# LayerNorm cross-attention with 16 heads, GELU output projection and residual

A Trainium2 kernel in raw Bass, and a series of changes to it. Each change is traced through the code, then its result is given.

Each of 32 batches passes through four steps, one per unit of four heads, and `all_batches` runs the batches from -1 to `B` so that normalisation of the next batch, attention of this one and the output of the previous one overlap. PE, Act and DVE walk the entry lists `FIRST[s]` and `SECOND`, Pool walks `FIRST[s]` alone, and SP issues the tile, restack, residual and store DMAs. Most float32 products are made from float32r high and low halves, split off by Act (high) and by DVE or Pool (low). Four PSUM banks hold scores, two hold the attention output, and two `gen` banks are shared in the order of `GEN`. Inside the batches, ordering between engines comes from counting semaphores whose targets are computed from the batch, unit and entry indices.

## The reference

~~~python
import numpy as np
import jax
import jax.numpy as jnp
def _softmax(x, axis=-1):
    return jax.nn.softmax(x, axis=axis)
def _gelu(x):
    return jax.nn.gelu(x, approximate=True)
def _silu(x):
    return jax.nn.silu(x)
def _sigmoid(x):
    return jax.nn.sigmoid(x)
def _layernorm(x, axis=-1, eps=1e-05):
    m = jnp.mean(x, axis=axis, keepdims=True)
    v = jnp.var(x, axis=axis, keepdims=True)
    return (x - m) / jnp.sqrt(v + eps)
def _scatter_add(tgt, idx, src, axis=0):
    return tgt.at[idx].add(src)
def _segment_sum(src, seg, n):
    return jax.ops.segment_sum(src, seg, n)
kernel_name = 'mk_xattn_seq_d1_seqx_r2_8ccbed'
def setup_inputs(seed: int=0):
    np.random.seed(seed)
    _w = jnp.asarray
    def _rec_inputs():
        import jax
        import jax.numpy as jnp
        _rk = jax.random.key(seed)
        x = -0.0002928 + 1 * jax.random.normal(jax.random.fold_in(_rk, 1), (32, 512, 512), jnp.float32)
        _lenS = 512 - jax.random.randint(jax.random.fold_in(_rk, 7), (32,), 0, max(1, 512 // 4) + 1, jnp.int32)
        _lenS2 = 512 - jax.random.randint(jax.random.fold_in(_rk, 8), (32,), 0, max(1, 512 // 4) + 1, jnp.int32)
        _ctx_1024P = jax.random.normal(jax.random.fold_in(_rk, 11), (32, 16, 512), jnp.float32)
        _ctx_1024c = jax.random.dirichlet(jax.random.fold_in(_rk, 511), 0.3 * jnp.ones((16,), jnp.float32), (32, 512))
        _ctx_1024t = jnp.einsum('bsk,bkd->bsd', _ctx_1024c, _ctx_1024P)
        _ctx_1024t = _ctx_1024t * jax.lax.rsqrt(jnp.mean(jnp.square(_ctx_1024t)) + 1e-12) * 0.953939
        ctx_1024 = 2.81802e-05 + 1.00001 * (_ctx_1024t + 0.3 * jax.random.normal(jax.random.fold_in(_rk, 611), (32, 512, 512), jnp.float32))
        return (x, ctx_1024)
    x, ctx_1024 = _rec_inputs()
    def _L0_xattn_setup():
        import jax, jax.numpy as jnp
        import numpy as np
        D_Q = 512
        D_KV = 512
        D_ATTN = 512
        NUM_HEADS = 16
        D_HEAD = D_ATTN // NUM_HEADS
        def layer_norm(x, gamma, beta, eps=1e-05):
            mu = jnp.mean(x, axis=-1, keepdims=True)
            var = jnp.var(x, axis=-1, keepdims=True)
            return (x - mu) * jax.lax.rsqrt(var + eps) * gamma + beta
        key = jax.random.key(seed)
        ks = jax.random.split(key, 10)
        B, N_q, N_kv = (4, 512, 2048)
        s_q = 1.0 / np.sqrt(D_Q)
        s_kv = 1.0 / np.sqrt(D_KV)
        s_a = 1.0 / np.sqrt(D_ATTN)
        return {'q': jax.random.normal(ks[0], (B, N_q, D_Q), jnp.float32), 'kv': jax.random.normal(ks[1], (B, N_kv, D_KV), jnp.float32), 'q_norm_g': jnp.ones((D_Q,), jnp.float32), 'q_norm_b': jnp.zeros((D_Q,), jnp.float32), 'kv_norm_g': jnp.ones((D_KV,), jnp.float32), 'kv_norm_b': jnp.zeros((D_KV,), jnp.float32), 'Wq': jax.random.normal(ks[2], (D_Q, D_ATTN), jnp.float32) * s_q, 'Wk': jax.random.normal(ks[3], (D_KV, D_ATTN), jnp.float32) * s_kv, 'Wv': jax.random.normal(ks[4], (D_KV, D_ATTN), jnp.float32) * s_kv, 'Wo': jax.random.normal(ks[5], (D_ATTN, D_Q), jnp.float32) * s_a, 'bo': jnp.zeros((D_Q,), jnp.float32)}
    _L0_xattn_all = _L0_xattn_setup()
    _L0_xattn_in = {k: v for k, v in _L0_xattn_all.items() if k in ('q_norm_g', 'q_norm_b', 'kv_norm_g', 'kv_norm_b', 'Wq', 'Wk', 'Wv', 'Wo', 'bo')}
    del _L0_xattn_all
    return {'x': x, 'ctx_1024': ctx_1024, 'L0_xattn_q_norm_g': _L0_xattn_in['q_norm_g'], 'L0_xattn_q_norm_b': _L0_xattn_in['q_norm_b'], 'L0_xattn_kv_norm_g': _L0_xattn_in['kv_norm_g'], 'L0_xattn_kv_norm_b': _L0_xattn_in['kv_norm_b'], 'L0_xattn_Wq': _L0_xattn_in['Wq'], 'L0_xattn_Wk': _L0_xattn_in['Wk'], 'L0_xattn_Wv': _L0_xattn_in['Wv'], 'L0_xattn_Wo': _L0_xattn_in['Wo'], 'L0_xattn_bo': _L0_xattn_in['bo']}
def reference(x, ctx_1024, L0_xattn_q_norm_g, L0_xattn_q_norm_b, L0_xattn_kv_norm_g, L0_xattn_kv_norm_b, L0_xattn_Wq, L0_xattn_Wk, L0_xattn_Wv, L0_xattn_Wo, L0_xattn_bo):
    import jax
    import jax.numpy as jnp
    def _L0_xattn_ref(q, kv, q_norm_g, q_norm_b, kv_norm_g, kv_norm_b, Wq, Wk, Wv, Wo, bo):
        import jax, jax.numpy as jnp
        import numpy as np
        D_Q = 512
        D_KV = 512
        D_ATTN = 512
        NUM_HEADS = 16
        D_HEAD = D_ATTN // NUM_HEADS
        def layer_norm(x, gamma, beta, eps=1e-05):
            mu = jnp.mean(x, axis=-1, keepdims=True)
            var = jnp.var(x, axis=-1, keepdims=True)
            return (x - mu) * jax.lax.rsqrt(var + eps) * gamma + beta
        B, N_q, _ = q.shape
        N_kv = kv.shape[1]
        qn = layer_norm(q, q_norm_g, q_norm_b)
        kvn = layer_norm(kv, kv_norm_g, kv_norm_b)
        Q = (qn @ Wq).reshape(B, N_q, NUM_HEADS, D_HEAD).transpose(0, 2, 1, 3)
        K = (kvn @ Wk).reshape(B, N_kv, NUM_HEADS, D_HEAD).transpose(0, 2, 1, 3)
        V = (kvn @ Wv).reshape(B, N_kv, NUM_HEADS, D_HEAD).transpose(0, 2, 1, 3)
        scores = jnp.einsum('bhqd,bhkd->bhqk', Q, K) / jnp.sqrt(jnp.float32(D_HEAD))
        attn = jax.nn.softmax(scores, axis=-1)
        ctx = jnp.einsum('bhqk,bhkd->bhqd', attn, V)
        ctx = ctx.transpose(0, 2, 1, 3).reshape(B, N_q, D_ATTN)
        out = q + jax.nn.gelu(ctx @ Wo + bo, approximate=False)
        return out
    x = _L0_xattn_ref(x, ctx_1024, L0_xattn_q_norm_g, L0_xattn_q_norm_b, L0_xattn_kv_norm_g, L0_xattn_kv_norm_b, L0_xattn_Wq, L0_xattn_Wk, L0_xattn_Wv, L0_xattn_Wo, L0_xattn_bo)
    return x
_drawn_inputs = setup_inputs
def setup_inputs(seed=0):
    import zlib
    import numpy as np
    out = dict(_drawn_inputs(seed))
    spreads = {'L0_xattn_q_norm_g': (1.0, 0.6),
     'L0_xattn_q_norm_b': (0.0, 0.76),
     'L0_xattn_kv_norm_g': (1.0, 0.2),
     'L0_xattn_kv_norm_b': (0.0, 0.1),
     'L0_xattn_bo': (0.0, 0.1)}
    factors = {}
    for name, (base, spread) in spreads.items():
        noise = np.random.default_rng([zlib.crc32(name.encode()), seed]).standard_normal(out[name].shape)
        drawn = base * np.exp(spread * noise) if base else spread * noise
        out[name] = jnp.asarray(drawn.astype(out[name].dtype))
    for name, factor in factors.items():
        out[name] = (out[name] * factor).astype(out[name].dtype)
    return out
~~~

## The kernel

This version passes the check below.

~~~python
from contextlib import ExitStack
import concourse.bass as bass
from concourse import mybir
ALU = mybir.AluOpType
ACT = mybir.ActivationFunctionType
AX_X = mybir.AxisListType.X
F32 = mybir.dt.float32
F32R = mybir.dt.float32r
P = 128
D = 512
NC = D // P
HEADS = 16
DH = D // HEADS
HU = P // DH
NU = HEADS // HU
KROWS = 3 * DH
SROW = KROWS
SCALE = float(DH) ** -0.5
EPS = 1e-5
NSLOT = 5
TILE_SLOT = [3, 4, 0, 1, 2, 3, 4, 0]
FIRST = [
    [("st", 0), ("c", 0), ("v", 0), ("st", 1), ("pv", 0), ("v", 1), ("split", 0), ("st", 2), ("pv", 1), ("v", 2),
     ("st", 3), ("pv", 2), ("v", 3)],
    [("st", 0), ("c", 0), ("o", 0), ("st", 1), ("pv", 0), ("o", 1), ("gelu", 0), ("st", 2), ("pv", 1), ("o", 2),
     ("st", 3), ("pv", 2), ("o", 3), ("gelu", 2), ("split", 0)],
    [("ln", 0), ("ln", 1), ("c", 0), ("split", 0), ("ln", 2), ("st", 0), ("x", 0), ("ln", 3), ("x", 1), ("ln", 4),
     ("st", 1), ("pv", 0), ("x", 2), ("x", 3), ("ln", 5), ("x", 4), ("st", 2), ("pv", 1), ("ln", 6), ("x", 5),
     ("st", 3), ("ln", 7), ("x", 6), ("ln", 8), ("x", 7), ("pv", 2)],
    [("st", 0), ("c", 0), ("st", 1), ("pv", 0), ("split", 0), ("st", 2), ("pv", 1), ("st", 3), ("pv", 2)],
]
SECOND = [("s", 0), ("q", 0), ("pv", 3), ("s", 1), ("q", 1), ("q", 2), ("s", 2), ("k", 0), ("s", 3), ("k", 1),
          ("m", 0), ("k", 2), ("z", 0)]
GEN = []
for _s in range(NU):
    for _kind, _n in FIRST[_s]:
        if _kind == "v":
            GEN.append(("v", 0, _n, NC))
        if _kind == "o":
            GEN.append(("o", -1, _n, NC))
        if _kind == "x":
            GEN.append(("x", 1, _n, 2 * NC))
    for _kind, _off in (("q", 2), ("k", 2), ("m", 1), ("z", 0)):
        GEN.append((_kind, (_s + _off) // NU, (_s + _off) % NU, NU))
assert len(GEN) % 2 == 0
def build(nc, x, ctx_in, q_g, q_b, kv_g, kv_b, wq, wk, wv, wo, bo, out):
    B = x.shape[0]
    with ExitStack() as es:
        def sb(name, shape, dt=F32):
            return es.enter_context(nc.sbuf_tensor(name, shape, dt))
        def ps(name):
            return es.enter_context(nc.psum_tensor(name, [P, D], F32))
        def sem(name):
            return es.enter_context(nc.semaphore(name))
        w_hl = {n: sb(f"w_{n}", [P, 2, NC, D], F32R) for n in "qkvo"}
        q_stack = sb("q_stack", [P, 2, HU, D], F32R)
        k_stack = sb("k_stack", [P, 2, HU, D], F32R)
        q_nat = sb("q_nat", [P, 2, D], F32R)
        k_nat = sb("k_nat", [P, 2, D], F32R)
        xt = {"x": sb("xT", [P, 2, NC, D], F32R), "c": sb("cT", [P, 2, NC, D], F32R)}
        v_sb = sb("v_sb", [P, NC, D])
        probs = sb("probs", [P, NC, HU, D])
        ctx_hl = sb("ctx_hl", [P, 2, NU, D], F32R)
        ctx_n = sb("ctx_n", [P, D])
        tok = sb("tok", [P, NSLOT, D])
        rows = sb("rows", [P, D], F32R)
        ident = sb("ident", [P, P])
        ones = sb("ones", [P, DH])
        maxes = sb("maxes", [P, 2, HU * NC])
        stats = sb("stats", [P, 2, 6])
        moments = sb("moments", [P, 2, 2])
        var_eps = sb("var_eps", [P, 8])
        rstd = sb("rstd", [P, 8])
        minus_half = sb("minus_half", [P, 1])
        bias_q = sb("bias_q", [P, NU])
        bias_k = sb("bias_k", [P, NU])
        bias_v = sb("bias_v", [P, NU])
        norm_cols = sb("norm_cols", [P, 4, NC])
        score = [ps(f"score{i}") for i in range(NC)]
        ctx_ps = [ps(f"ctx{i}") for i in range(2)]
        gen = [ps(f"gen{i}") for i in range(2)]
        full = {k: sem(f"{k}_in_psum") for k in "vomzxqk"}
        free = {k: sem(f"{k}_out_of_psum") for k in "vomzxqk"}
        st_full = sem("st_full")
        s_full = sem("s_full")
        exp_done = sem("exp_done")
        max_done = sem("max_done")
        pv_done = sem("pv_done")
        q_hi = sem("q_hi")
        k_hi = sem("k_hi")
        x_hi = sem("x_hi")
        m_hi = sem("m_hi")
        q_stacked = sem("q_stacked")
        k_stacked = sem("k_stacked")
        shift_rows = sem("shift_rows")
        pool_added = sem("pool_added")
        ctx_read = sem("ctx_read")
        ctx_hi = sem("ctx_hi")
        ctx_split = sem("ctx_split")
        res_loaded = [sem(f"res_loaded{i}") for i in range(2)]
        res_added = sem("res_added")
        stored = [sem(f"stored{i}") for i in range(2)]
        tile_loaded = [sem(f"tile_loaded{i}") for i in range(8)]
        ln_stats = sem("ln_stats")
        ln_aggr = sem("ln_aggr")
        ln_var = sem("ln_var")
        ln_rstd = sem("ln_rstd")
        ln_done = sem("ln_done")
        ln_clear = sem("ln_clear")
        consts = sem("consts")
        w_loaded = sem("w_loaded")
        cols_loaded = sem("cols_loaded")
        bias_mm = sem("bias_mm")
        bias_cols = sem("bias_cols")
        bo_mm = sem("bo_mm")
        bo_row = sem("bo_row")
        bo_hi = sem("bo_hi")
        bo_lo = sem("bo_lo")
        bo_placed = sem("bo_placed")
        w_scaled = sem("w_scaled")
        w_hi = sem("w_hi")
        w_ready = sem("w_ready")
        x_v = x.rearrange("b (i p) d -> (b i) p d", p=P)
        c_v = ctx_in.rearrange("b (i p) d -> (b i) p d", p=P)
        out_v = out.rearrange("b (i p) d -> (b i) p d", p=P)
        def known(b):
            return isinstance(b, int)
        def raw(ap):
            return ap.bitcast(F32)
        def valid(b):
            return not known(b) or 0 <= b < B
        def wait(eng, s, value):
            if not known(value) or value > 0:
                eng.wait_ge(s, value)
        def wait_all(eng, *pairs):
            values = [v if known(v) else eng.snap(v) for _, v in pairs]
            for (s, _), v in zip(pairs, values):
                wait(eng, s, v)
        def unit(b, s, off):
            return b + (s + off) // NU, (s + off) % NU
        def bank_of(kind, off, n):
            return [g[:3] for g in GEN].index((kind, off, n))
        def gen_bank(eng, b, kind, off, n):
            at = bank_of(kind, off, n)
            back = at - 2
            while True:
                k2, off2, n2, per = GEN[back % len(GEN)]
                b2 = b + off2 + back // len(GEN)
                if known(b2) and b2 < 0 and back < -len(GEN) * 3:
                    break
                if valid(b2):
                    wait(eng, free[k2], b2 * per + n2 + 1)
                    break
                back -= 2
            return gen[at % 2]
        def gen_at(kind, off, n):
            return gen[bank_of(kind, off, n) % 2]
        def all_batches(eng, batch):
            batch(-1)
            batch(0)
            with eng.Fori(1, B - 1) as b:
                batch(b)
            batch(B - 1)
            batch(B)
        block = es.enter_context(nc.Block())
        @block.sync
        def _(sp):
            for n, w in enumerate((wq, wk, wv, wo)):
                sp.dma_start(probs[:, n], w.rearrange("(c p) n -> p c n", p=P)).then_inc(w_loaded, 16)
            sp.wait_ge(bo_lo, 1)
            sp.dma_start(raw(rows[SROW:SROW + 1, :]), raw(k_nat[0:1, 0, :])).then_inc(bo_placed, 16)
            sp.dma_start(raw(rows[SROW + 1:SROW + 2, :]), raw(k_nat[0:1, 1, :])).then_inc(bo_placed, 16)
            sp.wait_ge(bo_placed, 32)
            def load_tile(b, i):
                if i in (0, 1):
                    wait(sp, full["x"], 8 * (b - 1) + 6 + i)
                elif i in (2, 3):
                    wait(sp, stored[i - 2], 16 * (2 * (b - 2) + 2))
                    if not valid(b - 2) and i == 2:
                        wait(sp, full["x"], 8 * b)
                    if not valid(b - 2) and i == 3:
                        wait(sp, full["x"], 8 * (b - 1) + 4)
                elif i == 4:
                    wait(sp, res_added, 4 * (b - 1))
                    if not valid(b - 2):
                        wait(sp, full["x"], 8 * (b - 1) + 5)
                else:
                    wait(sp, full["x"], 8 * b + i - 4)
                src = x_v[NC * b + i] if i < NC else c_v[NC * b + i - NC]
                sp.dma_start(tok[:, TILE_SLOT[i], :], src).then_inc(tile_loaded[i], 16)
            def load_residual(b, i):
                sp.dma_start(tok[:, i % 2, :], x_v[NC * b + i]).then_inc(res_loaded[i % 2], 16)
            def restack(bu, u, nat, stack, parts, ready, done):
                t = NU * bu + u
                wait_all(sp, (free[ready], t + 1), (st_full, 16 * (t - 1)))
                for place, part in enumerate(parts):
                    for j in range(HU):
                        sp.dma_start(raw(stack[DH * place:DH * (place + 1), u % 2, j, :]),
                                     raw(nat[DH * j:DH * (j + 1), part, :])).then_inc(done, 16)
            def batch(b):
                for s in range(NU):
                    if s == 0 and valid(b + 1):
                        for i in range(2):
                            load_tile(b + 1, i)
                    if s == 1 and valid(b - 1):
                        for i in range(NC):
                            wait(sp, res_added, 4 * (b - 1) + i + 1)
                            sp.dma_start(out_v[NC * (b - 1) + i], tok[:, i % 2, :]).then_inc(stored[i % 2], 16)
                            if i < 2:
                                wait(sp, stored[i], 16 * (2 * (b - 1) + 1))
                                load_residual(b - 1, i + 2)
                    if s == 1 and valid(b + 1):
                        for i in range(2, 5):
                            load_tile(b + 1, i)
                    if s == 2 and valid(b + 1):
                        for i in range(5, 8):
                            load_tile(b + 1, i)
                    if s == 3 and valid(b):
                        if valid(b + 1):
                            wait(sp, full["x"], 8 * (b + 2))
                        elif known(b):
                            wait(sp, stored[0], 16 * 2 * b)
                            wait(sp, stored[1], 16 * 2 * b)
                        for i in range(2):
                            load_residual(b, i)
                    b2, u2 = unit(b, s, 2)
                    b1, u1 = unit(b, s, 1)
                    if valid(b2):
                        restack(b2, u2, q_nat, q_stack, (0, 0, 1), "q", q_stacked)
                    if valid(b1):
                        wait(sp, free["m"], NU * b1 + u1 + 1)
                        for part in range(2):
                            sp.dma_start(
                                raw(q_stack[SROW + part:SROW + part + 1, u1 % 2, :, :].rearrange(
                                    "o h (c n) -> o (h c) n", n=P)),
                                raw(rows[0:HU * NC, P * part:P * (part + 1)])).then_inc(shift_rows, 16)
                    if valid(b2):
                        restack(b2, u2, k_nat, k_stack, (0, 1, 0), "k", k_stacked)
            all_batches(sp, batch)
            for i in range(2):
                sp.wait_ge(stored[i], 16 * 2 * B)
        @block.gpsimd
        def _(pool):
            pool.memset(ident[:], 0.0).then_inc(consts, 1)
            pool.memset(ones[:], 1.0).then_inc(consts, 1)
            pool.memset(minus_half[:], -0.5).then_inc(consts, 1)
            pool.wait_ge(consts, 3)
            pool.memset(k_stack[SROW:SROW + 2, :, :, :].bitcast(F32), 1.0).then_inc(consts, 1)
            pool.wait_ge(consts, 4)
            pool.affine_select(out=ident[:], in_=ident[:], compare_op=ALU.not_equal, fill=1.0, base=0,
                               pattern=[[-1, P]], channel_multiplier=1).then_inc(consts, 1)
            def add(t, dst, src, chunks, pvs):
                wait(pool, exp_done, 16 * t + 4 * chunks)
                wait(pool, pv_done, 4 * t + pvs)
                pool.tensor_tensor(probs[:, dst], probs[:, dst], probs[:, src], ALU.add).then_inc(pool_added, 1)
            def residual(b, i):
                wait(pool, free["o"], 4 * b + i + 1)
                wait(pool, res_loaded[i % 2], 16 * (2 * b + i // 2 + 1))
                pool.tensor_tensor(tok[:, i % 2], tok[:, i % 2], tok[:, 2], ALU.add).then_inc(res_added, 1)
            def batch(b):
                for s in range(NU):
                    t = NU * b + s
                    for kind, n in FIRST[s]:
                        if kind == "pv" and n == 1 and valid(b):
                            add(t, 0, 1, 2, 1)
                        if kind == "gelu" and valid(b - 1):
                            residual(b - 1, n)
                            residual(b - 1, n + 1)
                        if kind == "ln" and n < 8 and valid(b + 1):
                            wait(pool, ln_var, 8 * (b + 1) + n + 1)
                            pool.tensor_tensor(rstd[:, n:n + 1], var_eps[:, n:n + 1], minus_half[:],
                                               ALU.pow).then_inc(ln_rstd, 1)
                        if kind == "split" and valid(unit(b, s, -1)[0]):
                            bp, u = unit(b, s, -1)
                            wait(pool, ctx_hi, NU * bp + u + 1)
                            pool.tensor_tensor(ctx_hl[:, 1, u], ctx_n[:], ctx_hl[:, 0, u].bitcast(F32),
                                               ALU.subtract).then_inc(ctx_split, 1)
                    if valid(b):
                        add(t, 2, 3, 4, 3)
                        wait(pool, pool_added, 3 * t + 2)
                        add(t, 0, 2, 4, 3)
            all_batches(pool, batch)
        @block.scalar
        def _(act):
            for n, col in enumerate((q_g, q_b, kv_g, kv_b)):
                act.dma_start(norm_cols[:, n, :], col.rearrange("(c p) -> p c", p=P),
                              allow_slow_non_contiguous=True).then_inc(cols_loaded, 16)
            act.dma_start(ctx_n[0:1, :], bo.rearrange("(a n) -> a n", a=1)).then_inc(cols_loaded, 16)
            act.wait_ge(bo_row, 1)
            act.activation(k_nat[0:1, 0, :], ctx_n[0:1, :], ACT.Identity).then_inc(bo_hi, 1)
            for n, name in enumerate("qkvo"):
                act.wait_ge(w_scaled, 4 * (n + 1))
                for c in range(NC):
                    act.activation(w_hl[name][:, 0, c, :], probs[:, n, c, :], ACT.Identity).then_inc(w_hi, 1)
            def batch(b):
                for s in range(NU):
                    t = NU * b + s
                    for kind, n in FIRST[s]:
                        if kind == "st" and valid(b):
                            if n == 0:
                                wait(act, full["z"], t)
                            for j in range(HU):
                                wait(act, st_full, 16 * t + 4 * n + j + 1)
                                act.activation(probs[:, n, j, :], score[j][:], ACT.Exp,
                                               scale=SCALE).then_inc(exp_done, 1)
                        if kind == "v" and valid(b):
                            wait(act, full["v"], 4 * b + n + 1)
                            act.activation(v_sb[:, n, :], gen_at("v", 0, n)[:], ACT.Identity).then_inc(free["v"], 1)
                        if kind == "gelu" and valid(b - 1):
                            for i in (n, n + 1):
                                wait(act, full["o"], 4 * (b - 1) + i + 1)
                                wait(act, res_added, 4 * (b - 1) + i)
                                if i == 0 and known(b) and b - 1 < B - 1:
                                    pass
                                act.activation(tok[:, 2, :], gen_at("o", -1, i)[:], ACT.Gelu).then_inc(free["o"], 1)
                        if kind == "x" and valid(b + 1):
                            wait(act, full["x"], 8 * (b + 1) + n + 1)
                            act.activation(xt["x" if n < NC else "c"][:, 0, :, P * (n % NC):P * (n % NC + 1)],
                                           gen_at("x", 1, n)[:].rearrange("p (c n) -> p c n", c=NC),
                                           ACT.Identity).then_inc(x_hi, 1)
                        if kind == "split" and valid(unit(b, s, -1)[0]):
                            bp, u = unit(b, s, -1)
                            wait(act, ctx_read, NU * bp + u + 1)
                            if u == 0:
                                wait(act, full["o"], NC * b)
                            act.activation(ctx_hl[:, 0, u, :], ctx_n[:], ACT.Identity).then_inc(ctx_hi, 1)
                    b2, u2 = unit(b, s, 2)
                    b1, u1 = unit(b, s, 1)
                    for kind, n in SECOND:
                        if kind == "q" and n == 2 and valid(b2):
                            wait(act, full["q"], NU * b2 + u2 + 1)
                            wait(act, q_stacked, 16 * 12 * (NU * b2 + u2))
                            act.activation(q_nat[:, 0, :], gen_at("q", (s + 2) // NU, u2)[:], ACT.Identity,
                                           bias=bias_q[:, u2:u2 + 1]).then_inc(q_hi, 1)
                        if kind == "k" and n == 2 and valid(b2):
                            wait(act, full["k"], NU * b2 + u2 + 1)
                            wait(act, k_stacked, 16 * 12 * (NU * b2 + u2))
                            act.activation(k_nat[:, 0, :], gen_at("k", (s + 2) // NU, u2)[:], ACT.Identity,
                                           bias=bias_k[:, u2:u2 + 1]).then_inc(k_hi, 1)
                        if kind == "m" and valid(b1):
                            wait(act, full["m"], NU * b1 + u1 + 1)
                            wait(act, shift_rows, 32 * (NU * b1 + u1))
                            act.activation(rows[0:HU * NC, 0:P], gen_at("m", (s + 1) // NU, u1)[0:HU * NC, 0:P],
                                           ACT.Identity).then_inc(m_hi, 1)
            act.wait_ge(bo_placed, 32)
            act.wait_ge(bias_cols, 3)
            all_batches(act, batch)
        @block.vector
        def _(dve):
            dve.wait_ge(cols_loaded, 16 * 5)
            for n, dst in enumerate((bias_q, bias_k, bias_v)):
                dve.wait_ge(bias_mm, n + 1)
                dve.tensor_copy(dst[:], score[n][:, 0:NU]).then_inc(bias_cols, 1)
            dve.wait_ge(bo_mm, 1)
            dve.tensor_tensor(ctx_n[0:1, :], score[3][0:1, :], ctx_n[0:1, :], ALU.add).then_inc(bo_row, 1)
            dve.wait_ge(bo_hi, 1)
            dve.tensor_tensor(k_nat[0:1, 1, :], ctx_n[0:1, :], k_nat[0:1, 0, :].bitcast(F32),
                              ALU.subtract).then_inc(bo_lo, 1)
            for n, gain in enumerate((0, 2, 2, None)):
                for c in range(NC):
                    w = probs[:, n, c, :]
                    if gain is None:
                        dve.tensor_scalar(w, w, 1.0, None, ALU.mult).then_inc(w_scaled, 1)
                    else:
                        dve.tensor_scalar(w, w, norm_cols[:, gain, c:c + 1], None, ALU.mult).then_inc(w_scaled, 1)
            for n, name in enumerate("qkvo"):
                for c in range(NC):
                    dve.wait_ge(w_hi, 4 * n + c + 1)
                    dve.tensor_tensor(w_hl[name][:, 1, c, :], probs[:, n, c, :],
                                      w_hl[name][:, 0, c, :].bitcast(F32), ALU.subtract).then_inc(w_ready, 1)
            def ln_step(b, n):
                k = 8 * b + n
                if n < 8:
                    wait(dve, tile_loaded[n], 16 * (b + 1))
                    wait(dve, ln_aggr, k - 1)
                    dve.bn_stats(stats[:, n % 2, :], tok[:, TILE_SLOT[n], :]).then_inc(ln_stats, 1)
                    wait(dve, ln_stats, k + 1)
                if n == 0:
                    wait(dve, ln_done, k)
                    dve.memset(var_eps[:], 0.0).then_inc(ln_clear, 1)
                else:
                    tile = tok[:, TILE_SLOT[n - 1], :]
                    wait(dve, ln_rstd, k)
                    dve.tensor_scalar(tile, tile, moments[:, (n - 1) % 2, 0:1], rstd[:, n - 1:n], ALU.subtract,
                                      ALU.mult).then_inc(ln_done, 1)
                if n < 8:
                    dve.bn_aggr(moments[:, n % 2, :], stats[:, n % 2, :]).then_inc(ln_aggr, 1)
                    if n == 0:
                        wait(dve, ln_clear, b + 1)
                    wait(dve, ln_aggr, k + 1)
                    dve.tensor_scalar(var_eps[:, n:n + 1], moments[:, n % 2, 1:2], EPS, None,
                                      ALU.add).then_inc(ln_var, 1)
            def split_low(dst, psum, hi, hi_sem, value, done, bias=None):
                wait(dve, hi_sem, value)
                if bias is None:
                    dve.tensor_tensor(dst, psum, hi.bitcast(F32), ALU.subtract).then_inc(done, 1)
                else:
                    dve.scalar_tensor_tensor(out=dst, in0=psum, scalar=bias, in1=hi.bitcast(F32), op0=ALU.add,
                                             op1=ALU.subtract).then_inc(done, 1)
            def batch(b):
                for s in range(NU):
                    for kind, n in FIRST[s]:
                        if kind == "ln" and valid(b + 1):
                            ln_step(b + 1, n)
                        if kind == "x" and valid(b + 1):
                            src = xt["x" if n < NC else "c"]
                            cols = slice(P * (n % NC), P * (n % NC + 1))
                            split_low(src[:, 1, :, cols], gen_at("x", 1, n)[:].rearrange("p (c n) -> p c n", c=NC),
                                      src[:, 0, :, cols], x_hi, 8 * (b + 1) + n + 1, free["x"])
                        if kind == "c" and valid(unit(b, s, -1)[0]):
                            bp, u = unit(b, s, -1)
                            tp = NU * bp + u
                            wait(dve, full["z"], tp + 1)
                            wait(dve, ctx_split, tp)
                            dve.reciprocal(ctx_n[:], gen_at("z", 0, u)[:]).then_inc(free["z"], 1)
                            wait(dve, free["z"], tp + 1)
                            dve.tensor_tensor(ctx_n[:], ctx_ps[u % 2][:], ctx_n[:], ALU.mult).then_inc(ctx_read, 1)
                    b2, u2 = unit(b, s, 2)
                    b1, u1 = unit(b, s, 1)
                    t1 = NU * b1 + u1
                    for kind, n in SECOND:
                        if kind == "s" and valid(b1):
                            if n == 0:
                                wait(dve, full["m"], t1 - 1)
                            for i in range(NC):
                                wait(dve, s_full, 16 * t1 + 4 * n + i + 1)
                                dve.tensor_reduce(maxes[:, u1 % 2, 4 * n + i:4 * n + i + 1], score[i][:], AX_X,
                                                  ALU.max, negate=True).then_inc(max_done, 1)
                        if kind == "q" and n == 2 and valid(b2):
                            split_low(q_nat[:, 1, :], gen_at("q", (s + 2) // NU, u2)[:], q_nat[:, 0, :], q_hi,
                                      NU * b2 + u2 + 1, free["q"], bias_q[:, u2:u2 + 1])
                        if kind == "k" and n == 2 and valid(b2):
                            split_low(k_nat[:, 1, :], gen_at("k", (s + 2) // NU, u2)[:], k_nat[:, 0, :], k_hi,
                                      NU * b2 + u2 + 1, free["k"], bias_k[:, u2:u2 + 1])
                        if kind == "m" and valid(b1):
                            split_low(rows[0:HU * NC, P:2 * P], gen_at("m", (s + 1) // NU, u1)[0:HU * NC, 0:P],
                                      rows[0:HU * NC, 0:P], m_hi, t1 + 1, free["m"])
            all_batches(dve, batch)
        @block.tensor
        def _(pe):
            pe.wait_ge(consts, 5)
            pe.wait_ge(cols_loaded, 16 * 5)
            pe.wait_ge(w_loaded, 16 * 4)
            for n, shift in enumerate((1, 3, 3)):
                for u in range(NU):
                    for c in range(NC):
                        mm = pe.matmul(score[n][:, u:u + 1], probs[:, n, c, P * u:P * (u + 1)],
                                       norm_cols[:, shift, c:c + 1], start=(c == 0), stop=(c == NC - 1))
                mm.then_inc(bias_mm, 1)
            pe.wait_ge(bias_cols, 3)
            for u in range(NU):
                mm = pe.matmul(score[3][0:1, :], bias_v[:, u:u + 1], probs[:, 3, u, :], start=(u == 0),
                               stop=(u == NU - 1))
            mm.then_inc(bo_mm, 1)
            pe.wait_ge(w_ready, 16)
            pe.wait_ge(bo_placed, 32)
            PAIRS = ((0, 0), (0, 1), (1, 0))
            def product(bank, stat, mov, pairs, first, last):
                for n, (sp_, mp_) in enumerate(pairs):
                    for c in range(NC):
                        mm = pe.matmul(bank[:, :], stat(sp_, c), mov(mp_, c), start=(first and n == 0 and c == 0),
                                       stop=(last and n == len(pairs) - 1 and c == NC - 1))
                return mm
            def batch(b):
                for s in range(NU):
                    t = NU * b + s
                    b2, u2 = unit(b, s, 2)
                    b1, u1 = unit(b, s, 1)
                    t1, t2 = NU * b1 + u1, NU * b2 + u2
                    def pv(n):
                        wait(pe, exp_done, 16 * t + 4 * n + 4)
                        if n == 0:
                            wait(pe, ctx_read, t - 1)
                        if s == 0:
                            wait(pe, free["v"], 4 * b + n + 1)
                        for j in range(HU):
                            lo = P * s + DH * j
                            mm = pe.matmul(ctx_ps[s % 2][DH * j:DH * (j + 1), :], v_sb[:, n, lo:lo + DH],
                                           probs[:, n, j, :], start=(n == 0), stop=(n == NC - 1))
                        mm.then_inc(pv_done, 1)
                    for kind, n in FIRST[s]:
                        if kind == "st" and valid(b):
                            if n == 0:
                                wait(pe, shift_rows, 32 * (t + 1))
                            for j in range(HU):
                                if n == 0:
                                    wait(pe, max_done, 16 * t + 12 + j + 1)
                                else:
                                    wait(pe, exp_done, 16 * t + 4 * (n - 1) + j + 1)
                                pe.matmul(score[j][:, :], k_stack[0:SROW + 2, s % 2, j, P * n:P * (n + 1)],
                                          q_stack[0:SROW + 2, s % 2, j, :], start=True,
                                          stop=True).then_inc(st_full, 1)
                        if kind == "pv" and valid(b):
                            pv(n)
                        if kind == "v" and valid(b):
                            bank = gen_bank(pe, b, "v", 0, n)
                            product(bank, lambda h, c: xt["c"][:, h, c, P * n:P * (n + 1)],
                                    lambda h, c: w_hl["v"][:, h, c, :], PAIRS, True, True).then_inc(full["v"], 1)
                        if kind == "o" and valid(b - 1):
                            wait(pe, ctx_split, NU * b)
                            bank = gen_bank(pe, b, "o", -1, n)
                            product(bank, lambda h, c: ctx_hl[:, h, c, P * n:P * (n + 1)],
                                    lambda h, c: w_hl["o"][:, h, c, :], PAIRS, True, False)
                            pe.matmul(bank[:, :], k_stack[SROW:SROW + 2, 0, 0, 0:P], rows[SROW:SROW + 2, :],
                                      start=False, stop=True).then_inc(full["o"], 1)
                        if kind == "x" and valid(b + 1):
                            wait(pe, ln_done, 8 * (b + 1) + n + 1)
                            bank = gen_bank(pe, b, "x", 1, n)
                            for c in range(NC):
                                mm = pe.matmul(bank[:, P * c:P * (c + 1)],
                                               tok[:, TILE_SLOT[n], P * c:P * (c + 1)], ident[:], start=True,
                                               stop=True, is_transpose=True)
                            mm.then_inc(full["x"], 1)
                    for kind, n in SECOND:
                        if kind == "pv" and valid(b):
                            pv(n)
                        if kind == "s" and valid(b1):
                            if n == 0:
                                wait(pe, q_stacked, 16 * 12 * (t1 + 1))
                                wait(pe, k_stacked, 16 * 12 * (t1 + 1))
                            for i in range(NC):
                                if n == 0:
                                    wait(pe, exp_done, 16 * (t1 - 1) + 12 + i + 1)
                                else:
                                    wait(pe, max_done, 16 * t1 + 4 * (n - 1) + i + 1)
                                pe.matmul(score[i][:, :], q_stack[0:KROWS, u1 % 2, n, P * i:P * (i + 1)],
                                          k_stack[0:KROWS, u1 % 2, n, :], start=True, stop=True).then_inc(s_full, 1)
                        if kind in "qk" and valid(b2):
                            off = (s + 2) // NU
                            if n == 0:
                                bank = gen_bank(pe, b, kind, off, u2)
                                if u2 == 0:
                                    wait(pe, free["x"], 8 * b2 + (4 if kind == "q" else 8))
                            bank = gen_at(kind, off, u2)
                            src = xt["x" if kind == "q" else "c"]
                            mm = product(bank, lambda h, c: w_hl[kind][:, h, c, P * u2:P * (u2 + 1)],
                                         lambda h, c: src[:, h, c, :], PAIRS[n:n + 1], n == 0, n == 2)
                            if n == 2:
                                mm.then_inc(full[kind], 1)
                        if kind == "m" and valid(b1):
                            bank = gen_bank(pe, b, "m", (s + 1) // NU, u1)
                            wait(pe, max_done, 16 * (t1 + 1))
                            pe.matmul(bank[0:HU * NC, 0:P], maxes[:, u1 % 2, :], ident[:], start=True, stop=True,
                                      is_transpose=True).then_inc(full["m"], 1)
                        if kind == "z" and valid(b):
                            bank = gen_bank(pe, b, "z", 0, s)
                            wait(pe, pool_added, 3 * t + 3)
                            for j in range(HU):
                                mm = pe.matmul(bank[DH * j:DH * (j + 1), :], ones[:], probs[:, 0, j, :], start=True,
                                               stop=True)
                            mm.then_inc(full["z"], 1)
            all_batches(pe, batch)
_INS = ["x", "ctx_1024", "L0_xattn_q_norm_g", "L0_xattn_q_norm_b", "L0_xattn_kv_norm_g", "L0_xattn_kv_norm_b",
        "L0_xattn_Wq", "L0_xattn_Wk", "L0_xattn_Wv", "L0_xattn_Wo", "L0_xattn_bo"]
def kernel(**inputs):
    import numpy as np
    import concourse.bacc as bacc
    from concourse.bass_utils import run_bass_kernel_spmd
    nc = bacc.Bacc("TRN2", target_bir_lowering=False, num_devices=1)
    arrays, args = {}, []
    for name in _INS:
        a = np.ascontiguousarray(inputs[name])
        arrays[f"in_{name}"] = a
        args.append(nc.dram_tensor(f"in_{name}", a.shape, mybir.dt.from_np(a.dtype), kind="ExternalInput").ap())
    shape = arrays["in_x"].shape
    args.append(nc.dram_tensor("out_0", shape, F32, kind="ExternalOutput").ap())
    build(nc, *args)
    r = run_bass_kernel_spmd(nc, [arrays], core_ids=[0])
    return r.results[0]["out_0"]
~~~

## The check

Each version is built for the chip and then run in the instruction-level simulator with its race detector on. The run must end, and the outputs must be finite and agree with the reference within bounds. A version can fail by a data race (a PSUM bank conflict among them), a semaphore race, a deadlock, NaN or inf, wrong values, a read of memory that it has not written, or a refusal by the build. The simulator fills memory that was never written with NaN and refuses most reads of bytes that still belong to an earlier tile.

## Change 1, to the kernel above

~~~diff
--- before.py
+++ after.py
@@ -24,9 +24,9 @@
      ("st", 3), ("pv", 2), ("v", 3)],
     [("st", 0), ("c", 0), ("o", 0), ("st", 1), ("pv", 0), ("o", 1), ("gelu", 0), ("st", 2), ("pv", 1), ("o", 2),
      ("st", 3), ("pv", 2), ("o", 3), ("gelu", 2), ("split", 0)],
-    [("ln", 0), ("ln", 1), ("c", 0), ("split", 0), ("ln", 2), ("st", 0), ("x", 0), ("ln", 3), ("x", 1), ("ln", 4),
-     ("st", 1), ("pv", 0), ("x", 2), ("x", 3), ("ln", 5), ("x", 4), ("st", 2), ("pv", 1), ("ln", 6), ("x", 5),
-     ("st", 3), ("ln", 7), ("x", 6), ("ln", 8), ("x", 7), ("pv", 2)],
+    [("ln", 0), ("ln", 1), ("c", 0), ("split", 0), ("st", 0), ("x", 0), ("ln", 2), ("x", 1), ("ln", 3), ("st", 1),
+     ("pv", 0), ("x", 2), ("ln", 4), ("x", 3), ("ln", 5), ("st", 2), ("pv", 1), ("x", 4), ("ln", 6), ("x", 5),
+     ("ln", 7), ("st", 3), ("pv", 2), ("x", 6), ("x", 7)],
     [("st", 0), ("c", 0), ("st", 1), ("pv", 0), ("split", 0), ("st", 2), ("pv", 1), ("st", 3), ("pv", 2)],
 ]
 SECOND = [("s", 0), ("q", 0), ("pv", 3), ("s", 1), ("q", 1), ("q", 2), ("s", 2), ("k", 0), ("s", 3), ("k", 1),
~~~

The change reorders the `ln`, `x`, `st` and `pv` entries of `FIRST[2]`, which PE, Act, DVE and Pool walk, and the new list ends without `("ln", 8)`. Two things are to be checked: whether the entries order `st`, `pv`, `ln` and `x` so that no engines wait on each other in a circle, and whether `ln_done` reaches `8 * (b + 1) + n + 1` for every `x` entry.

PE, Act, DVE and Pool walk `FIRST[2]` in the same order. Each `st` and `pv` waits for counts raised by entries ahead of it, for `st_full` on Act, by PE in the same entry or, for `shift_rows`, by SP: `("pv", 1)` on Pool, for instance, needs the `Exp` of `("st", 1)`. `("x", n)` needs the tile normalised by `("ln", n + 1)`, and `("ln", 1)` to `("ln", 7)` each stand ahead of `("x", 0)` to `("x", 6)`. The loads of tiles 5, 6 and 7 wait for `x` 0, 1 and 2, which precede `ln` 5, 6 and 7. These entries form no circle.

`ln_done` is raised only in the `else` branch of `ln_step`, for `n` of 1 or more. The list ends its `ln` entries at 7, so a batch adds 7 counts. In `batch(-1)`, `("x", 7)` makes PE run `wait(pe, ln_done, 8 * (b + 1) + n + 1)` for 8.

PE therefore never raises `full["x"]` to 8. Act waits for that count, and DVE waits in `split_low` for `x_hi` at 8 from Act. The next `ln_done` increment lies on DVE behind that wait. DVE waits for Act, Act for PE, PE for DVE.

Verdict: it deadlocks.

Result: the version deadlocked.

~~~text
DeadlockException: Deadlock detected!
simulate(): machine quiescent with 20 timeline(s) still parked — deadlock:
  core 0 I-1042: parked on SemWait { wait: SyncWait { sync_type: semaphore, id: 104, ant_name: Some("x_in_psum"), wait_mode: sem_ge_imm, wait_value: Some(8), wait_reg: None }, receive_overhead_ns: 8 }
  core 0 I-1044: parked on DeviceAcquire { device: Engine { engine: Activation, component: WAIT_STAGE }, role: OTHER, parts: DeviceParts { mask: 65535, mode: 0 } }
  core 0 I-1046: parked on DeviceAcquire { device: Engine { engine: Activation, component: WAIT_STAGE }, role: OTHER, parts: DeviceParts { mask: 65535, mode: 0 } }
  core 0 I-1048: parked on DeviceAcquire { device: Engine { engine: Activation, component: WAIT_STAGE }, role: OTHER, parts: DeviceParts { mask: 65535, mode: 0 } }
[cut]
~~~

## Change 2, to the kernel above

~~~diff
--- before.py
+++ after.py
@@ -132,10 +132,6 @@
         def wait(eng, s, value):
             if not known(value) or value > 0:
                 eng.wait_ge(s, value)
-        def wait_all(eng, *pairs):
-            values = [v if known(v) else eng.snap(v) for _, v in pairs]
-            for (s, _), v in zip(pairs, values):
-                wait(eng, s, v)
         def unit(b, s, off):
             return b + (s + off) // NU, (s + off) % NU
         def bank_of(kind, off, n):
@@ -192,7 +188,7 @@
                 sp.dma_start(tok[:, i % 2, :], x_v[NC * b + i]).then_inc(res_loaded[i % 2], 16)
             def restack(bu, u, nat, stack, parts, ready, done):
                 t = NU * bu + u
-                wait_all(sp, (free[ready], t + 1), (st_full, 16 * (t - 1)))
+                wait(sp, free[ready], t + 1)
                 for place, part in enumerate(parts):
                     for j in range(HU):
                         sp.dma_start(raw(stack[DH * place:DH * (place + 1), u % 2, j, :]),
~~~

The change deletes `wait_all` and leaves `restack` waiting on `free[ready]` alone, without the `st_full` wait. Two things are to be checked: whether `free["q"]` at `t + 1` implies that the `st` matmuls of unit `t - 2` have finished reading the same half of `q_stack`, and whether `free["k"]` at `t + 1` implies the same for `k_stack`.

In step `s` of batch `b`, write T = 4b + s. `restack` gets t = T + 2 and overwrites rows 0 to 95 of half `u2 % 2`, the half of unit T. PE reads that half of `q_stack` in the 16 `st` matmuls of `FIRST[s]`, all issued before `("q", 2)` in `SECOND`. The Trainium skill (TensorE: Matmul & The Clock Gate) states that matmuls start and complete in program order, so `full["q"]` at t + 1 follows all 16. Act waits for it before `q_hi`, and DVE waits for `q_hi` before raising `free["q"]`. The count t + 1 implies those reads are over.

For `k_stack`, `("k", 2)` also follows `FIRST[s]` on PE, and `full["k"]`, `k_hi` and `free["k"]` form the same kind of chain at t + 1. The unit's `s` matmuls ran one step earlier. The `o` matmul reads only rows 96 and 97, which `restack` does not write.

`restack` held the sole call of `wait_all`, so no name is left undefined. Both rewrites stay ordered behind their readers.

Verdict: it passes the check.

Result: the version passed the check.

## Change 3, on top of change 2

~~~diff
--- before.py
+++ after.py
@@ -314,7 +314,7 @@
                             act.activation(xt["x" if n < NC else "c"][:, 0, :, P * (n % NC):P * (n % NC + 1)],
                                            gen_at("x", 1, n)[:].rearrange("p (c n) -> p c n", c=NC),
                                            ACT.Identity).then_inc(x_hi, 1)
-                        if kind == "split" and valid(unit(b, s, -1)[0]):
+                        if kind == "c" and valid(unit(b, s, -1)[0]):
                             bp, u = unit(b, s, -1)
                             wait(act, ctx_read, NU * bp + u + 1)
                             if u == 0:
~~~

The change moves the scalar engine's write of `ctx_hl[:, 0, u, :]` from the `split` entries of `FIRST` to the `c` entries. Two things are to be checked: whether `ctx_n` stays unchanged until Pool's `split` has read it, and whether `full["o"]` can reach `NC * b` while the scalar engine waits at `c` in `FIRST[1]`, ahead of its later `Exp` and `Gelu` work.

Inside the batches `ctx_n` is written only by DVE at `c`, behind `wait(dve, ctx_split, tp)`. Pool raises `ctx_split` after its `split` has read `ctx_n`, and Pool's read itself follows `ctx_hi` from Act. An earlier read by Act changes none of this, so `ctx_n` stays intact until Pool has read it.

In `FIRST[1]`, `c` stands second, ahead of `("o", 0)`. There `u` is 0, and Act runs `wait(act, full["o"], NC * b)`. In batch 0 that value is 0 and no wait is emitted. In batch 1 it is 4. Act has by then done the `Exp` work of units 0 to 4 and of `("st", 0)` of unit 5, so `exp_done` is 84.

PE issues `("o", 0)`, `("st", 1)`, `("pv", 0)` and `("o", 1)`, which bring `full["o"]` to 2. Its `("st", 2)` then waits for `exp_done` at 16 * 5 + 4 + 1 = 85. That count is Act's `Exp` for `("st", 1)`, behind `c`. `("o", 2)` and `("o", 3)` lie behind `("st", 2)`. Act waits for PE and PE for Act.

Verdict: it deadlocks.

Result: the version deadlocked.

~~~text
DeadlockException: Deadlock detected!
simulate(): machine quiescent with 31 timeline(s) still parked — deadlock:
  core 0 I-1354: parked on SemWait { wait: SyncWait { sync_type: semaphore, id: 101, ant_name: Some("o_in_psum"), wait_mode: sem_ge_reg, wait_value: None, wait_reg: Some("Activation_tmp_1227") }, receive_overhead_ns: 8 }
  core 0 I-1356: parked on DeviceAcquire { device: Engine { engine: Activation, component: WAIT_STAGE }, role: OTHER, parts: DeviceParts { mask: 65535, mode: 0 } }
  core 0 I-2399: parked on SemWait { wait: SyncWait { sync_type: semaphore, id: 115, ant_name: Some("s_full"), wait_mode: sem_ge_reg, wait_value: None, wait_reg: Some("DVE_tmp_2396") }, receive_overhead_ns: 7 }
[cut]
~~~

## Change 4, on top of change 2

~~~diff
--- before.py
+++ after.py
@@ -266,7 +266,7 @@
                             wait(pool, ln_var, 8 * (b + 1) + n + 1)
                             pool.tensor_tensor(rstd[:, n:n + 1], var_eps[:, n:n + 1], minus_half[:],
                                                ALU.pow).then_inc(ln_rstd, 1)
-                        if kind == "split" and valid(unit(b, s, -1)[0]):
+                        if kind == "c" and valid(unit(b, s, -1)[0]):
                             bp, u = unit(b, s, -1)
                             wait(pool, ctx_hi, NU * bp + u + 1)
                             pool.tensor_tensor(ctx_hl[:, 1, u], ctx_n[:], ctx_hl[:, 0, u].bitcast(F32),
~~~

The change moves Pool's subtraction into `ctx_hl[:, 1, u]` from the `split` entries of `FIRST` to the `c` entries, leaving the scalar engine's half at `split`. Two things are to be checked: whether `ctx_hi` can reach its value in `FIRST[1]` before Pool's `residual` calls raise `res_added`, and whether Pool's wait at `c` in `FIRST[2]` can end before its later `ln` steps run.

In batch 1 at `FIRST[1]`, `unit(b, s, -1)` is (1, 0), and Pool reaches `c` as its second entry and waits for `ctx_hi` at 5. Units 0 to 3 have raised it to 4. The fifth increment is Act's at `("split", 0)`, the last entry of the list. Ahead of it Act meets `("gelu", 0)`: `i` = 0 needs `res_added` at 0, but `i` = 1 runs `wait(act, res_added, 4 * (b - 1) + i)` for 1.

That count comes from Pool's `residual(b - 1, n)` at `("gelu", 0)`, which stands behind `c` on Pool. Pool waits for Act's `split`, Act waits for Pool's `residual`, and the circle is closed. Batch 0 escapes it because its `gelu` entries are guarded by `valid(b - 1)`.

In `FIRST[2]`, DVE's `c` follows only `("ln", 0)` and `("ln", 1)`, whose single need from Pool there is the `ln_rstd` of `("ln", 0)`, ahead of `c` on Pool. `split` is the first entry of that list on which Act acts. That wait can end before `("ln", 2)`; the circle in `FIRST[1]` stops every engine.

Verdict: it deadlocks.

Result: the version deadlocked.

~~~text
DeadlockException: Deadlock detected!
simulate(): machine quiescent with 32 timeline(s) still parked — deadlock:
  core 0 I-1377: parked on SemWait { wait: SyncWait { sync_type: semaphore, id: 132, ant_name: Some("res_added"), wait_mode: sem_ge_reg, wait_value: None, wait_reg: Some("Activation_tmp_1368") }, receive_overhead_ns: 8 }
  core 0 I-1379: parked on DeviceAcquire { device: Engine { engine: Activation, component: WAIT_STAGE }, role: OTHER, parts: DeviceParts { mask: 65535, mode: 0 } }
  core 0 I-2399: parked on SemWait { wait: SyncWait { sync_type: semaphore, id: 115, ant_name: Some("s_full"), wait_mode: sem_ge_reg, wait_value: None, wait_reg: Some("DVE_tmp_2396") }, receive_overhead_ns: 7 }
[cut]
~~~

## Change 5, to the kernel above

~~~diff
--- before.py
+++ after.py
@@ -192,7 +192,7 @@
                 sp.dma_start(tok[:, i % 2, :], x_v[NC * b + i]).then_inc(res_loaded[i % 2], 16)
             def restack(bu, u, nat, stack, parts, ready, done):
                 t = NU * bu + u
-                wait_all(sp, (free[ready], t + 1), (st_full, 16 * (t - 1)))
+                wait(sp, free[ready], t + 1)
                 for place, part in enumerate(parts):
                     for j in range(HU):
                         sp.dma_start(raw(stack[DH * place:DH * (place + 1), u % 2, j, :]),
~~~

The change makes `restack` wait on `free[ready]` only, dropping its `st_full` wait and leaving `wait_all` defined but uncalled. Two things are to be checked: whether the tensor engine's order puts every `st` read of a stack half before the product whose `free[ready]` count releases its rewrite, and whether that holds for both `q_stack` and `k_stack` across batch boundaries.

PE walks `FIRST[s]` and then `SECOND` in each step. At unit T = 4b + s, the 16 `st` matmuls read half `s % 2` of both stacks. The `q` and `k` products of unit t = T + 2 follow in `SECOND`, and `restack` rewrites the same half for t. The Trainium skill (TensorE: Matmul & The Clock Gate) says that matmuls finish in issue order. Hence `full["q"]` and `full["k"]` at t + 1, placed on the last matmul of each product, follow every `st` read of T, and the `s` reads of T, which PE issued one step earlier. Act waits for these counts before `q_hi` and `k_hi`, and DVE waits for those before raising `free[ready]`, so SP's wait for t + 1 covers the reads.

At a batch boundary the index keeps counting: batch 0, step 3 has T = 3 and rewrites half 1 for t = 5, batch 1, unit 1. In `batch(-1)` steps 2 and 3 give t = 0 and 1, for which no earlier `st` exists. Rows 96 and 97 of `k_stack`, read by `o`, lie outside the 96 rows written. The order holds for `q_stack` and `k_stack` in every batch.

Verdict: it passes the check.

Result: the version passed the check.

## Change 6, on top of change 2

~~~diff
--- before.py
+++ after.py
@@ -20,14 +20,14 @@
 NSLOT = 5
 TILE_SLOT = [3, 4, 0, 1, 2, 3, 4, 0]
 FIRST = [
-    [("st", 0), ("c", 0), ("v", 0), ("st", 1), ("pv", 0), ("v", 1), ("split", 0), ("st", 2), ("pv", 1), ("v", 2),
-     ("st", 3), ("pv", 2), ("v", 3)],
-    [("st", 0), ("c", 0), ("o", 0), ("st", 1), ("pv", 0), ("o", 1), ("gelu", 0), ("st", 2), ("pv", 1), ("o", 2),
-     ("st", 3), ("pv", 2), ("o", 3), ("gelu", 2), ("split", 0)],
-    [("ln", 0), ("ln", 1), ("c", 0), ("split", 0), ("ln", 2), ("st", 0), ("x", 0), ("ln", 3), ("x", 1), ("ln", 4),
-     ("st", 1), ("pv", 0), ("x", 2), ("x", 3), ("ln", 5), ("x", 4), ("st", 2), ("pv", 1), ("ln", 6), ("x", 5),
-     ("st", 3), ("ln", 7), ("x", 6), ("ln", 8), ("x", 7), ("pv", 2)],
-    [("st", 0), ("c", 0), ("st", 1), ("pv", 0), ("split", 0), ("st", 2), ("pv", 1), ("st", 3), ("pv", 2)],
+    [("st", 0), ("v", 0), ("st", 1), ("pv", 0), ("v", 1), ("c", 0), ("st", 2), ("pv", 1), ("v", 2), ("st", 3),
+     ("pv", 2), ("v", 3)],
+    [("st", 0), ("o", 0), ("st", 1), ("pv", 0), ("o", 1), ("gelu", 0), ("st", 2), ("pv", 1), ("o", 2), ("st", 3),
+     ("pv", 2), ("o", 3), ("gelu", 2), ("c", 0)],
+    [("ln", 0), ("ln", 1), ("st", 0), ("x", 0), ("ln", 2), ("x", 1), ("ln", 3), ("st", 1), ("pv", 0), ("x", 2),
+     ("ln", 4), ("x", 3), ("ln", 5), ("st", 2), ("pv", 1), ("x", 4), ("ln", 6), ("x", 5), ("ln", 7), ("st", 3),
+     ("pv", 2), ("x", 6), ("x", 7), ("c", 0)],
+    [("st", 0), ("st", 1), ("pv", 0), ("st", 2), ("pv", 1), ("c", 0), ("st", 3), ("pv", 2)],
 ]
 SECOND = [("s", 0), ("q", 0), ("pv", 3), ("s", 1), ("q", 1), ("q", 2), ("s", 2), ("k", 0), ("s", 3), ("k", 1),
           ("m", 0), ("k", 2), ("z", 0)]
@@ -164,8 +164,8 @@
             for n, w in enumerate((wq, wk, wv, wo)):
                 sp.dma_start(probs[:, n], w.rearrange("(c p) n -> p c n", p=P)).then_inc(w_loaded, 16)
             sp.wait_ge(bo_lo, 1)
-            sp.dma_start(raw(rows[SROW:SROW + 1, :]), raw(k_nat[0:1, 0, :])).then_inc(bo_placed, 16)
-            sp.dma_start(raw(rows[SROW + 1:SROW + 2, :]), raw(k_nat[0:1, 1, :])).then_inc(bo_placed, 16)
+            sp.dma_start(rows[SROW:SROW + 1, :], k_nat[0:1, 0, :]).then_inc(bo_placed, 16)
+            sp.dma_start(rows[SROW + 1:SROW + 2, :], k_nat[0:1, 1, :]).then_inc(bo_placed, 16)
             sp.wait_ge(bo_placed, 32)
             def load_tile(b, i):
                 if i in (0, 1):
@@ -182,10 +182,10 @@
                         wait(sp, full["x"], 8 * (b - 1) + 5)
                 else:
                     wait(sp, full["x"], 8 * b + i - 4)
-                src = x_v[NC * b + i] if i < NC else c_v[NC * b + i - NC]
+                src = x_v[b, i] if i < NC else c_v[b, i - NC]
                 sp.dma_start(tok[:, TILE_SLOT[i], :], src).then_inc(tile_loaded[i], 16)
             def load_residual(b, i):
-                sp.dma_start(tok[:, i % 2, :], x_v[NC * b + i]).then_inc(res_loaded[i % 2], 16)
+                sp.dma_start(tok[:, i % 2, :], x_v[b, i]).then_inc(res_loaded[i % 2], 16)
             def restack(bu, u, nat, stack, parts, ready, done):
                 t = NU * bu + u
                 wait(sp, free[ready], t + 1)
@@ -219,6 +219,9 @@
                             wait(sp, stored[1], 16 * 2 * b)
                         for i in range(2):
                             load_residual(b, i)
+                    if s == 3 and valid(b + 2):
+                        for i in range(2):
+                            load_tile(b + 2, i)
                     b2, u2 = unit(b, s, 2)
                     b1, u1 = unit(b, s, 1)
                     if valid(b2):
@@ -227,11 +230,13 @@
                         wait(sp, free["m"], NU * b1 + u1 + 1)
                         for part in range(2):
                             sp.dma_start(
-                                raw(q_stack[SROW + part:SROW + part + 1, u1 % 2, :, :].rearrange(
-                                    "o h (c n) -> o (h c) n", n=P)),
-                                raw(rows[0:HU * NC, P * part:P * (part + 1)])).then_inc(shift_rows, 16)
+                                q_stack[SROW + part:SROW + part + 1, u1 % 2, :, :].rearrange(
+                                    "o h (c n) -> o (h c) n", n=P),
+                                rows[0:HU * NC, P * part:P * (part + 1)]).then_inc(shift_rows, 16)
                     if valid(b2):
                         restack(b2, u2, k_nat, k_stack, (0, 1, 0), "k", k_stacked)
+            for i in range(2):
+                load_tile(0, i)
             all_batches(sp, batch)
             for i in range(2):
                 sp.wait_ge(stored[i], 16 * 2 * B)
@@ -240,7 +245,6 @@
             pool.memset(ident[:], 0.0).then_inc(consts, 1)
             pool.memset(ones[:], 1.0).then_inc(consts, 1)
             pool.memset(minus_half[:], -0.5).then_inc(consts, 1)
-            pool.wait_ge(consts, 3)
             pool.memset(k_stack[SROW:SROW + 2, :, :, :].bitcast(F32), 1.0).then_inc(consts, 1)
             pool.wait_ge(consts, 4)
             pool.affine_select(out=ident[:], in_=ident[:], compare_op=ALU.not_equal, fill=1.0, base=0,
@@ -279,8 +283,7 @@
         @block.scalar
         def _(act):
             for n, col in enumerate((q_g, q_b, kv_g, kv_b)):
-                act.dma_start(norm_cols[:, n, :], col.rearrange("(c p) -> p c", p=P),
-                              allow_slow_non_contiguous=True).then_inc(cols_loaded, 16)
+                act.dma_start(norm_cols[:, n, :], col.rearrange("(c p) -> p c", p=P)).then_inc(cols_loaded, 16)
             act.dma_start(ctx_n[0:1, :], bo.rearrange("(a n) -> a n", a=1)).then_inc(cols_loaded, 16)
             act.wait_ge(bo_row, 1)
             act.activation(k_nat[0:1, 0, :], ctx_n[0:1, :], ACT.Identity).then_inc(bo_hi, 1)
@@ -314,7 +317,7 @@
                             act.activation(xt["x" if n < NC else "c"][:, 0, :, P * (n % NC):P * (n % NC + 1)],
                                            gen_at("x", 1, n)[:].rearrange("p (c n) -> p c n", c=NC),
                                            ACT.Identity).then_inc(x_hi, 1)
-                        if kind == "split" and valid(unit(b, s, -1)[0]):
+                        if kind == "c" and valid(unit(b, s, -1)[0]):
                             bp, u = unit(b, s, -1)
                             wait(act, ctx_read, NU * bp + u + 1)
                             if u == 0:
~~~

The change reorders `FIRST` without `split` and `("ln", 8)`, moves the scalar split to `c`, adds early tile loads, indexes `x_v` and `c_v` by two subscripts, and drops several `raw` casts, a `consts` wait and a DMA flag. Two things are to be checked: whether `x_v[b, i]` names a `[P, D]` tile, and whether Pool still raises `ctx_split` for every unit.

`x_v` is rearranged to `"(b i) p d"`, 128 blocks of 128 by 512. `x_v[b, i]` therefore picks block `b` and row `i` in it, 512 values, while `tok[:, TILE_SLOT[i], :]` holds 65,536. It does not name a `[P, D]` tile. Pool raises `ctx_split` only under `kind == "split"`, and the new `FIRST` has no such entry, so that count stays 0 and DVE's later `c` waits on it could never end.

Neither is met first. `@block.sync` is the first block in `build`, and after the weight loads it issues `sp.dma_start(rows[SROW:SROW + 1, :], k_nat[0:1, 0, :])`, ahead of any call of `load_tile`. `rows` and `k_nat` are both declared `F32R`, and the `raw` bitcasts to `F32` are gone from this line.

The Trainium skill (DMA: Bandwidth & Descriptors) states that a float32r source is read as float32, so a float32r destination always casts. It adds that casting is allowed only on DMAs from GpSimd and that this is enforced at build time. This DMA is issued from SP, so the build refuses it.

Verdict: the build refuses it.

Result: the version was refused by the build.

~~~text
ValueError: only gpsimd can initiate dmas that cast (dtypes that differ, or float32r to float32r), but attempted to cast in_=AP(tensor=SBTensorHandle(name='k_nat', shape=VecI64([128, 2, 512]), dtype=dt.float32r, base_partition=0, manual_sbuf_range=None, manual_base_name=None, donated_from=None), offset=0, ap=[[1024, 1], [1, 512]], const_val=None, runtime_checks=(), dep_tracking_offset=None) to out=AP(tensor=SBTensorHandle(name='rows', shape=VecI64([128, 512]), dtype=dt.float32r, base_partition=0, manual_sbuf_range=None, manual_base_name=None, donated_from=None), offset=49152, ap=[[512, 1], [1, 512]], const_val=None, runtime_checks=(), dep_tracking_offset=None)
  line 566, in kernel: build(nc, *args)
  line 162, in build: @block.sync
  line 167, in _: sp.dma_start(rows[SROW:SROW + 1, :], k_nat[0:1, 0, :]).then_inc(bo_placed, 16)
~~~
